# A change to a kernel

A Trainium2 kernel in raw Bass. Each change is traced through the code before it is run; then its result is given, and at the end why.

## The inputs

The reference program's inputs, by name, type and shape:

~~~text
L0_attn_x: float32 [4, 512, 128]
L0_attn_Wq: float32 [128, 128]
L0_attn_bq: float32 [128]
L0_attn_Wk: float32 [128, 128]
L0_attn_bk: float32 [128]
L0_attn_Wv: float32 [128, 128]
L0_attn_bv: float32 [128]
L0_attn_Wo: float32 [128, 128]
L0_attn_bo: float32 [128]
L0_attn_rel_key: float32 [256, 8]
L0_ffn_w_gate: int32 [384, 128]
L0_ffn_w_up: int32 [384, 128]
L0_ffn_w_down: int32 [128, 384]
L1_attn_qW: float32 [4, 32, 32]
L1_attn_qb: float32 [4, 32]
L1_attn_kW: float32 [4, 32, 32]
L1_attn_kb: float32 [4, 32]
L1_attn_vW: float32 [4, 32, 32]
L1_attn_vb: float32 [4, 32]
L1_attn_oW: float32 [4, 32, 32]
L1_attn_ob: float32 [4, 32]
L1_attn_J: float32 [128]
L1_ffn_gate_w: float32 [8, 128]
L1_ffn_w1: float32 [512, 8, 128]
L1_ffn_b1: float32 [8, 512]
L1_ffn_w2: float32 [128, 8, 512]
L1_ffn_b2: float32 [8, 128]
~~~

## The kernel

This version passes the check below. Parts that the changes do not touch are left out, as marked.

~~~python
import numpy as np
import concourse.bass as bass
from concourse import mybir
from contextlib import ExitStack
class Signal:
    def __init__(self, sem, per):
        self.sem, self.per = sem, per
    def at(self, batch, n):
        return batch * self.per + n
def build_sandwich(nc, X, Wq, bq, Wk, bk, Wv, bv, Wo, bo, rel_key, w_gate, w_up, w_down,
                   qW, qb, kW, kb, vW, vb, oW, ob, J, gate_w, w1, b1, w2, b2, out):
    f32, f32r, i32, u32 = mybir.dt.float32, mybir.dt.float32r, mybir.dt.int32, mybir.dt.uint32
    ALU = mybir.AluOpType
    ACT = mybir.ActivationFunctionType
    AXX = mybir.AxisListType.X
    B, S, E = X.shape
    P = 128
    T = S // P
    NREL, D = rel_key.shape
    H = E // D
    OCT = 2
    HO = H // OCT
    QB = 8
    QS = 2 * QB
    NST = S // QS
    SPT = P // QS
    BPT = P // QB
    RR = QB * D
    HID = w_gate.shape[0]
    FT = HID // P
    NF, NE, _ = w1.shape
    MF = NF // P
    GH = 4
    HG = H // GH
    GR = GH * D
    KC = S // P
    NCH = HG * KC * GH
    QD = E // 4
    SCALE = float(D) ** -0.5
    DEQ = 1.0 / 127.0
    LN_EPS, QN_EPS = 1e-5, 1e-6
    MASKED = -1e30
    TWO_PI = 2.0 * np.pi
    GELU_C, GELU_S = 0.044715, float(np.sqrt(2.0 / np.pi))
    NB = 4
    UP_BANKS, DOWN_BANKS = (0, 5), (6, 7)
    NUP = len(UP_BANKS)
    SLOTS = 2 * GH
    NT = (2 * S + NE * (P - 1)) // P
    ROWS = NT * P
    assert HO * D == RR == 64 and HO == QB and E == P
    AM, QV, QS_BANK, B7 = 4, 5, 6, 7
    FILLS = {"H": (2, 4, 6, 8, 10),
             "F": (0, 5, 7, 9, 11, 13, 15, 17, 19, 25, 27, 29, 31, 33, 35), "N": (0, 2, 7, 9, 14)}
    RANKED = 14
    LAST = B - 1
    BY_GELU = LAST - 1
    NX = NT + 4
    def plan(quat_first=False):
        SL = 2 * NST
        other = [[] for _ in range((B + 2) * SL)]
        def put(r, first, stage, b, n, every=1):
            if 0 <= b < B:
                for k in range(n):
                    other[r * SL + first + k * every].append((stage, b))
        for r in range(B + 2):
# ... lines 67 to 75 left out
            if a < B:
# ... lines 77 to 79 left out
                put(r, 38 + late, "F", f, 12)
            else:
                put(r, 8, "F", f, 5)
                put(r, 16, "F", f, 20)
# ... lines 84 to 96 left out
                put(r, 59, "N", 1, 15)
                put(r, 30, "X", 0, NX, 2)
            if q - 1 == 2:
                put(r, 10, "N", 2, 5)
                put(r, 18, "N", 2, 15)
                put(r, 17, "X", 1, NX, 2)
                put(r, 33, "C", 0, 4, 3)
                put(r, 50, "C", 0, 4)
        for stage in "HHIHHIHHRHHIHHHH":
            yield (stage, 0)
        for r in range(B + 2):
            a, q = r, r - 2
            if a < B:
                yield ("A", a)
            for s in range(SL):
                now = [("A", a)] if a < B else []
                quat = [("Q", q)] if 0 <= q < B else []
                yield from quat + now if quat_first else now + quat
                yield from other[r * SL + s]
        yield from [("Q", LAST)] * 5
        for k in range(RANKED):
            yield ("N", LAST)
            if 2 <= k <= 6 or k >= RANKED - 2:
                yield ("X", LAST - 1)
        for k in range(NE):
            yield ("D", LAST)
            yield from [("X", LAST - 1)] * (3, 3, 3, 3, 0, 0, 0, 0)[k]
            yield from [("C", LAST - 2)] * (2, 2, 2, 2, 0, 0, 0, 0)[k]
            yield from [("C", LAST - 1)] * (0, 0, 0, 0, 0, 4, 2, 2)[k]
        yield ("D", LAST)
    TURNS = {"H": (2,), "F": (5, 25), "N": (7,)}
    fill_no, turn_no, met, scattered_by = {}, {}, {}, {}
    for stage, b in plan():
        piece = met.get((stage, b), 0)
        met[stage, b] = piece + 1
        if piece in FILLS.get(stage, ()):
            fill_no[stage, b, piece] = len(fill_no)
        if piece in TURNS.get(stage, ()):
            turn_no[stage, b, piece] = len(turn_no)
            if stage == "N" and b < LAST:
                scattered_by[len(turn_no)] = b + 1
    PREP = [("gate_up", 0), ("gate_up", 1), ("down", 2), ("small", None)]
    PREP += [(kind, e) for e in range(NE) for kind in ("w1", "w2")]
    NPREP = len(PREP)
    def take(stages, quat_first=False):
        begun = {}
        for stage, b in plan(quat_first):
            if stage in stages:
                if (stage, b) not in begun:
                    begun[stage, b] = stages[stage](b)
                next(begun[stage, b], None)
    ctx = ExitStack()
    with ctx:
        nc.disable_value_cache = True
        def sb(name, shape, dt=f32):
            return ctx.enter_context(nc.sbuf_tensor(name, shape, dt))
        def sem(name):
            return ctx.enter_context(nc.semaphore(name))
        ident = sb("ident", [P, P])
        ones = sb("ones", [1, P])
        eighth_mask = sb("eighth_mask", [P, QB])
        ahead_mask = sb("ahead_mask", [P, QS])
        ahead_pick = sb("ahead_pick", [P, 2, QB, HO])
        same_part = sb("same_part", [P, P])
        signs = sb("signs", [P, 4])
        eps_col = sb("eps_col", [P, 1])
# ... lines 163 to 176 left out
        rel_in = sb("rel_in", [P, NREL // P, D])
        wgT = sb("wgT", [P, HID])
        wuT = sb("wuT", [P, HID])
        wdT = sb("wdT", [P, FT, P])
        w_quat = sb("w_quat", [P, 4, 4, QD])
# ... lines 182 to 199 left out
        xnT = sb("xnT", [P, S])
# ... lines 201 to 207 left out
        with ExitStack() as shared:
            b1_two = shared.enter_context(nc.sbuf_tensor("b1_two", [P, NE, P], f32r))
            b1_pick = shared.enter_context(nc.sbuf_tensor("b1_pick", [P, MF * P], f32r))
            b1_tile = shared.enter_context(nc.sbuf_tensor("b1_tile", [P, 4, P], f32r))
# ... lines 212 to 218 left out
        hid = sb("hid", [P, FT, S])
# ... lines 220 to 243 left out
        with ExitStack() as shared:
            k_parts = shared.enter_context(nc.sbuf_tensor("k_parts", [P, HG, S], f32r))
            q_heads = shared.enter_context(nc.sbuf_tensor("q_heads", [P, 2, GH, S], f32r))
# ... lines 247 to 252 left out
        def part(n):
            taken[0] += n
            return space[:, taken[0] - n:taken[0]]
# ... lines 256 to 270 left out
        k_dram, q_dram = [[nc.dram_tensor(f"{n}_parts_{b}", [H, 4, D, S], f32, kind="Internal").ap() for b in range(B)]
                          for n in "kq"]
        q_nat_dram = [nc.dram_tensor(f"q_by_token_{b}", [T, BPT, QB, OCT * D, HO], f32, kind="Internal").ap()
                      for b in range(B)]
        x_dram = [nc.dram_tensor(f"x_by_expert_{b}", [ROWS, P], f32, kind="Internal").ap() for b in range(LAST)]
        y_dram = [nc.dram_tensor(f"y_by_expert_{b}", [ROWS, P], f32, kind="Internal").ap() for b in range(LAST)]
# ... lines 277 to 288 left out
        before, all_ones = head_T[:, 0:P], head_T[:, P:2 * P]
# ... lines 290 to 298 left out
        ps = ctx.enter_context(nc.psum_tensor("ps", [P, 8, 512], f32))
# ... lines 300 to 314 left out
        wf_ready = sem("wf_ready")
        prep_ps = sem("prep_ps")
        prep_act, prep_dve = sem("prep_act"), sem("prep_dve")
        qb_ready = sem("qb_ready")
        signs_done = sem("signs_done")
        j_ready = sem("j_ready")
        bias_ps = sem("bias_ps")
        bias_ready = sem("bias_ready")
        pick_ready = sem("pick_ready")
        heads_zero = sem("heads_zero")
        b7_full = sem("b7_full")
        b7_free = sem("b7_free")
        dve_chain = sem("dve_chain")
        act_chain = sem("act_chain")
        xn_ready = sem("xn_ready")
        qwide_ready = Signal(sem("qwide_ready"), T)
        q_nat_out = Signal(sem("q_nat_out"), 16)
        probs_zero = Signal(sem("probs_zero"), 2)
        scores_ready = Signal(sem("scores_ready"), NST)
        max_ready = Signal(sem("max_ready"), NST)
        exp_ready = Signal(sem("exp_ready"), OCT * NST)
        pT_ps = Signal(sem("pT_ps"), OCT * NST)
        pT_first = Signal(sem("pT_first"), NST)
        pT_second = Signal(sem("pT_second"), NST)
        av_ps = Signal(sem("av_ps"), T)
        outT_ready = Signal(sem("outT_ready"), T)
        turned_ps = Signal(sem("turned_ps"), T)
        attn_ready = Signal(sem("attn_ready"), T)
        attnT_ps = Signal(sem("attnT_ps"), T)
        attnT_ready = Signal(sem("attnT_ready"), T)
        ge_ready = Signal(sem("ge_ready"), FT)
        qnorm_ready = Signal(sem("qnorm_ready"), 2)
        k_half_ready = Signal(sem("k_half_ready"), 1)
        q_half_ready = Signal(sem("q_half_ready"), 1)
        k_out, q_out = [Signal(sem(f"{n}_out"), 16 * 4) for n in "kq"]
        k_spread = [Signal(sem(f"k_spread{hg}"), 16) for hg in range(HG)]
        q_spread = [Signal(sem(f"q_spread{hg}"), 16 * GH) for hg in range(HG)]
        s2_ready = Signal(sem("s2_ready"), NCH)
        e2_ready = Signal(sem("e2_ready"), NCH)
        av2_ps = Signal(sem("av2_ps"), HG * KC)
        outT2_ready = Signal(sem("outT2_ready"), HG)
        turned2_ps = Signal(sem("turned2_ps"), HG)
        attn2_ready = Signal(sem("attn2_ready"), HG)
        router_in = Signal(sem("router_in"), 1)
        router_exp = Signal(sem("router_exp"), 1)
        gates_ready = Signal(sem("gates_ready"), 1)
        gatesT_ps = Signal(sem("gatesT_ps"), 1)
        gatesT_ready = Signal(sem("gatesT_ready"), 1)
        accb_ps = Signal(sem("accb_ps"), 1)
        acc_ready = Signal(sem("acc_ready"), 1)
        moe_h_ps = Signal(sem("moe_h_ps"), NE * MF)
        moe_h_ready = Signal(sem("moe_h_ready"), NE * MF)
        moe_y_ps = Signal(sem("moe_y_ps"), NE)
        moe_y_used = Signal(sem("moe_y_used"), NE)
        x_final = Signal(sem("x_final"), 1)
        x_stored = Signal(sem("x_stored"), 16)
        ranked_in = Signal(sem("ranked_in"), 1)
        rows_ready = Signal(sem("rows_ready"), 1)
        tiles_ready = Signal(sem("tiles_ready"), 1)
        scattered = Signal(sem("scattered"), 16 * 2 * T)
        rows_zero = sem("rows_zero")
# ... lines 376 to 390 left out
        y_stored = [sem(f"y_stored{k}") for k in range(2)]
        y_gathered = [sem(f"y_gathered{b}") for b in range(LAST)]
        MATS = [qW, kW, vW, oW]
        QBIAS = [qb, kb, vb, ob]
        def quat_banks(b):
            return [QS_BANK] if b + 2 < B else [QS_BANK, 0]
        block = ctx.enter_context(nc.Block())
        @block.sync
        def _(sp):
# ... lines 400 to 422 left out
            def spread_k(b, hg):
                if b:
                    sp.wait_ge(s2_ready.sem, s2_ready.at(b - 1, (hg + 1) * GH * KC))
                sp.dma_start(k_parts[:, hg, :].bitcast(f32),
                             k_dram[b][hg * GH:(hg + 1) * GH].rearrange("g c d s -> (g c d) s")
                             ).then_inc(k_spread[hg].sem, 16)
            def spread_q(b, hg):
                if b * HG + hg >= 2:
                    sp.wait_ge(s2_ready.sem, s2_ready.at(b, (hg - 1) * GH * KC))
                for g in range(GH):
                    sp.dma_start(q_heads[g * GR:(g + 1) * GR, hg % 2, g, :].bitcast(f32),
                                 q_dram[b][hg * GH + g].rearrange("c d s -> (c d) s")).then_inc(q_spread[hg].sem, 16)
            def head(b):
                for _ in range(5):
                    yield
                sp.wait_ge(b7_free, fill_no["H", b, 4] + 1)
                sp.dma_start(q_nat_dram[b].rearrange("t n i e c -> (n i) t (e c)"), q_nat[:]).then_inc(q_nat_out.sem, 16)
                yield
            def relative(b):
                if b == 0:
                    sp.wait_ge(q_rel_zero, 1)
                sp.wait_ge(q_nat_out.sem, q_nat_out.at(b + 1, 0))
                for t in range(T):
                    if b * T + t >= 2:
                        sp.wait_ge(scores_ready.sem, scores_ready.at(b, SPT * (t - 1)))
                    for i in range(QB):
                        sp.dma_start(q_rel[i:P:QB, t % 2, :, i, :],
                                     q_nat_dram[b][t, :, i, :, :].rearrange("n e c -> e n c")).then_inc(q_rel_in[t % 2], 16)
                    yield
# ... lines 452 to 473 left out
            def spread(b):
                if b == 0:
                    sp.wait_ge(rows_zero, 16 * LAST)
                sp.wait_ge(k_half_ready.sem, k_half_ready.at(b, 1))
                for c in range(4):
# ... lines 479 to 492 left out
            def quat(b):
                for hg in range(2, HG):
                    for _ in range(17 if hg == 2 else GH * KC):
                        yield
                    spread_q(b, hg)
                yield
# ... lines 499 to 506 left out
                def load(j):
                    if b * NT + j >= 3:
                        sp.wait_ge(xT_ps.sem, xT_ps.at(b, j - 2))
                    sp.dma_start(xg[:, j % 3, :], x_dram[b][j * P:(j + 1) * P, :]).then_inc(xg_in[j % 3], 16)
# ... lines 511 to 521 left out
            def store(b):
                sp.wait_ge(x_final.sem, b + 1)
                sp.dma_start(out[b].rearrange("(t p) e -> p t e", p=P), x_all[:, b, :, :]
                             ).then_inc(x_stored.sem, 16)
            def sums(b):
                for _ in range(T + 3):
                    yield
                store(b)
                yield
            def all_experts(b):
                for _ in range(NE):
                    yield
                store(b)
                yield
# ... lines 536 to 539 left out
        def _(pool):
            done = [0]
            def step(ins):
                done[0] += 1
                ins.then_inc(pool_step, 1)
                pool.wait_ge(pool_step, done[0])
# ... lines 546 to 582 left out
            def relative(b):
                for t in range(T):
                    pool.wait_ge(b7_free, fill_no["H", b, 6] + 1)
                    if b * T + t >= 2:
                        pool.wait_ge(scores_ready.sem, scores_ready.at(b, SPT * (t - 1)))
                    pool.tensor_tensor(
                        out=q_wide[:, t % 2, :, :, :],
                        in0=qT[:, t * P:(t + 1) * P].rearrange("p (n i) -> p n i", i=QB)
                        .unsqueeze(3).broadcast_to([P, BPT, QB, HO]),
                        in1=eighth_mask[:].unsqueeze(1).unsqueeze(1).broadcast_to([P, BPT, QB, HO]),
                        op=ALU.mult).then_inc(qwide_ready.sem, 1)
                    yield
            def attention(b):
                if b >= 1:
                    pool.wait_ge(pT_ps.sem, pT_ps.at(b, 0))
                pool.memset(probs[:, :, 0:P], 0.0).then_inc(probs_zero.sem, 1)
                pool.memset(probs[:, :, P:S], 0.0).then_inc(probs_zero.sem, 1)
                yield
            def weights(b):
                for _ in range(45):
                    yield
                pool.wait_ge(prep_dve, NPREP // 2)
                pool.wait_ge(prep_act, (NPREP + 1) // 2)
                pool.wait_ge(toep_dma, 16 * QB)
                pool.memset(q_heads[:].bitcast(f32), 0.0).then_inc(heads_zero, 1)
            def norm(b):
                for _ in range(2):
                    yield
                if b == 0:
                    pool.wait_ge(b7_free, fill_no["H", LAST, 10] + 1)
                    pool.memset(all_ones, 1.0)
                    step(pool.memset(before, 1.0))
# ... lines 615 to 663 left out
            def sums(b):
                for k in range(2):
                    pool.wait_ge(y_stored[k], 16 * (((b + 1) * NT + 1 - k) // 2))
                if b >= 2:
                    pool.wait_ge(x_final.sem, b - 1)
                for t in range(T):
                    for k in range(2):
                        pool.indirect_dma_start(
                            y_got[b % 2][:, t, k, :], None, y_dram[b],
                            bass.IndirectOffsetOnAxis(ap=row_no[:, b, t, k:k + 1], axis=0)
                        ).then_inc(y_gathered[b], 16)
                    yield
            take({"R": relative, "A": attention, "W": weights, "N": norm, "X": by_expert, "C": sums})
        def turned_bank(b, n, o):
            return (QV, QS_BANK)[o] if b < 2 else 2 * (n % 2) + o
        def copy_pT(eng, copy, o, done, b, n):
            eng.wait_ge(pT_ps.sem, pT_ps.at(b, OCT * n + o + 1))
            t, c = n // SPT, n // SPT + 1
            if n % SPT == 0 and b * T + t >= 1:
                eng.wait_ge(av_ps.sem, av_ps.at(b, t))
            copy(probsT[:, o, 0:c, :, (n % SPT) * QB:(n % SPT + 1) * QB].rearrange("p c (z h) i -> p (c z) h i", z=2),
                 ps[:, turned_bank(b, n, o), 0:c * P].rearrange("p (k i h) -> p k h i", i=QB, h=HO)
                 ).then_inc(done.sem, 1)
# ... lines 687 to 703 left out
        def _(act):
            def copy(o, i):
                return nc.scalar.activation(o, i, ACT.Copy)
            chain = [0]
            def step(ins):
                chain[0] += 1
                ins.then_inc(act_chain, 1)
                act.wait_ge(act_chain, chain[0])
# ... lines 712 to 715 left out
            def distances(b):
                def shift(places):
                    for i in places:
                        c = S - QB - NREL + 1 + i
                        act.dma_start(toep[i:P:QB, c:c + NREL], rel_rows[i:P:QB, :]).then_inc(toep_dma, 16)
# ... lines 721 to 729 left out
                yield
            def full(stage, b, piece):
                act.wait_ge(b7_full, fill_no[stage, b, piece] + 1)
            bank7 = ps[:, B7, :]
            def head(b):
                for _ in range(3):
                    yield
                full("H", b, 2)
                copy(head_T[:], bank7).then_inc(b7_free, 1)
                yield
                yield
# ... lines 741 to 743 left out
                if b >= 1:
                    act.wait_ge(qwide_ready.sem, qwide_ready.at(b, 0))
                nc.scalar.activation(qT[:], bank7, ACT.Identity, bias=q_bias[:]).then_inc(b7_free, 1)
                yield
                yield
                full("H", b, 8)
                nc.scalar.activation(kT_two[:, b % 2, :], bank7, ACT.Identity, bias=k_bias[:])
                nc.scalar.activation(kT_far_two[:, b % 2, :], bank7, ACT.Identity, bias=far_bias[:]
                                     ).then_inc(b7_free, 1)
                yield
                yield
# ... lines 755 to 757 left out
                copy(v_two[:, b % 2, :, :, 0:D], bank7.rearrange("p (t h d) -> p t h d", t=T, d=D)
                     ).then_inc(b7_free, 1)
                yield
            def weights(b):
                for k in range(NPREP):
                    yield
                    if k % 2 == 0:
                        prep_copy(act, copy, k, prep_act)
                    yield
                yield
                act.wait_ge(bias_ps, 1)
                copy(qbias_col[:], bank7[:, 1:4])
                nc.scalar.mul(j_bias[:], bank7[:, 0:1], 0.1 / E).then_inc(bias_ready, 1)
                yield
            def attention(b):
                def exps(n):
                    act.wait_ge(max_ready.sem, max_ready.at(b, n + 1))
                    if n % SPT == 0:
                        act.wait_ge(probs_zero.sem, probs_zero.at(b, 1 if n == 0 else 2))
                    L = QS * (n + 1)
                    for o in range(OCT):
                        k = 2 * (n % 2) + o
                        if n >= 2:
                            act.wait_ge(pT_ps.sem, pT_ps.at(b, OCT * (n - 2) + o + 1))
                        nc.scalar.activation(probs[:, k, 0:L], ps[:, k, 0:L], ACT.Exp,
                                             bias=neg_max[:, n % 4, o:o + 1]).then_inc(exp_ready.sem, 1)
# ... lines 784 to 798 left out
            def copy_attnT(b, t):
                act.wait_ge(attnT_ps.sem, attnT_ps.at(b, t + 1))
                copy(attnT[:, t * P:(t + 1) * P].rearrange("p (n z i) -> p z n i", z=2, i=QB),
                     ps[:, AM, 0:P].rearrange("p (z n i) -> p z n i", z=2, i=QB)
                     ).then_inc(attnT_ready.sem, 1)
            def ffn(b):
                for _ in range(6):
                    yield
                full("F", b, 5)
                copy(xnT[:], bank7).then_inc(b7_free, 1)
                yield
                nc.scalar.preload_act_table_set("exp_and_others")
                for f in range(FT):
                    yield
                    full("F", b, 7 + 4 * f)
                    if f == 0 and b >= 1:
                        act.wait_ge(q_half_ready.sem, q_half_ready.at(b, 0))
                    nc.scalar.activation(hid[:, f, :], bank7, ACT.Tanh, scale=0.5).then_inc(ge_ready.sem, 1)
                    yield
                    yield
# ... lines 819 to 821 left out
                full("F", b, 25)
                copy(xnT[:], bank7).then_inc(b7_free, 1)
                yield
                nc.scalar.preload_act_table_set("natural_log_exp_and_others")
                for w in range(2):
# ... lines 827 to 831 left out
                    nc.scalar.activation(lin_sq, bank7, ACT.Square, bias=qbias_col[:, 1 - w:2 - w]
                                         ).then_inc(b7_free, 1)
                    yield
                    yield
                    full("F", b, 29 + 4 * w)
                    nc.scalar.activation(lin_sq, bank7, ACT.Ln, bias=eps_col[:]).then_inc(b7_free, 1)
                    act.wait_ge(b7_free, fill_no["F", b, 29 + 4 * w] + 1)
                    nc.scalar.activation(lin_sq, lin_sq, ACT.Exp, scale=-0.5).then_inc(qnorm_ready.sem, 1)
                    yield
                yield
                full("F", b, 35)
                copy(v2_two[:, b % 2, :, :, 0:D], bank7.rearrange("p (t h d) -> p t h d", t=T, d=D)
                     ).then_inc(b7_free, 1)
                yield
            def quat(b):
                banks = quat_banks(b)
                for i in range(NCH):
                    act.wait_ge(s2_ready.sem, s2_ready.at(b, i + 1))
                    if b * NCH + i >= SLOTS:
                        act.wait_ge(av2_ps.sem, av2_ps.at(b, i // GH - 1))
                    nc.scalar.activation(head_probs[:, i % SLOTS, :], ps[:, banks[i % len(banks)], :], ACT.Exp,
                                         bias=j_bias[:]).then_inc(e2_ready.sem, 1)
                    yield
            def norm(b):
# ... lines 856 to 858 left out
                full("N", b, 0)
                copy(attnT2, bank7).then_inc(b7_free, 1)
                for _ in range(7):
                    yield
                full("N", b, 7)
                copy(xnT[:], bank7).then_inc(b7_free, 1)
                if b == LAST:
                    nc.scalar.preload_act_table_set("exp_and_others")
# ... lines 867 to 915 left out
        def _(dve):
            chain = [0]
            def step(ins):
                chain[0] += 1
                ins.then_inc(dve_chain, 1)
                dve.wait_ge(dve_chain, chain[0])
            def full(stage, b, piece):
                dve.wait_ge(b7_full, fill_no[stage, b, piece] + 1)
            bank7 = ps[:, B7, :]
            def copy(o, i):
                return nc.vector.tensor_copy(o, i)
# ... lines 927 to 933 left out
            def distances(b):
# ... lines 935 to 937 left out
                BIG = 1.5 * 2.0 ** 23
                c1 = 6.28125
                c2 = float(np.float32(TWO_PI - c1))
                PI_IN = float(np.nextafter(np.float32(np.pi), np.float32(0)))
# ... lines 942 to 950 left out
            def carry_wait():
                return copy(spare[:, 0:1], ident[:, 0:1])
            def spread_of(src, mv):
                for t in range(T):
                    last = nc.vector.bn_stats(stats[:, t, :], src[:, t, :])
                step(last)
                carried = carry_wait()
                for t in range(T):
                    last = nc.vector.bn_aggr(mv[:, t, :], stats[:, t, :])
                step(last)
                return carried
# ... lines 962 to 978 left out
            def spread_xn(x, no):
                if no in scattered_by:
                    dve.wait_ge(scattered.sem, scattered.at(scattered_by[no], 0))
                for t in range(T):
                    nc.vector.tensor_scalar(xn[:, t, :], x[:, t, :], moments[:, t, 0:1], rstd[:, t:t + 1],
                                            ALU.subtract, ALU.mult).then_inc(xn_ready, 1)
            def add_normed(x, y, no, free):
# ... lines 986 to 995 left out
                if free:
                    carried.then_inc(b7_free, 1)
                yield
                root_of(moments, rstd[:])
# ... lines 1000 to 1005 left out
            def token_tiles(bank):
                return ps[:, bank, :].rearrange("p (t e) -> p t e", t=T)
            def head(b):
                dve.wait_ge(ld_x, 16 * (1 if b == 0 else B))
                spread_of(x_all[:, b, :, :], moments)
                yield
# ... lines 1012 to 1023 left out
                nc.vector.scalar_tensor_tensor(
                    out=q_nat[:], in0=token_tiles(B7), scalar=SCALE, op0=ALU.mult, op1=ALU.add,
                    in1=q_bias_nat[:].rearrange("p o d c -> p (o d c)").unsqueeze(1).broadcast_to([P, T, P])
                    ).then_inc(b7_free, 1)
                yield
            SIGN = {0: "+---", 1: "+++-", 2: "+-++", 3: "++-+"}
# ... lines 1030 to 1070 left out
            def copy_outT(b, t):
                dve.wait_ge(av_ps.sem, av_ps.at(b, t + 1))
                copy(outT[:], ps[:, AM, :]).then_inc(outT_ready.sem, 1)
            def divide(bank, dst, slots):
                o = ps[:, bank, :].rearrange("p (k g r) -> p k g r", k=4, g=GH)
                step(nc.vector.reciprocal(slots, o[:, :, :, D]))
                return nc.vector.tensor_tensor(out=dst, in0=o[:, :, :, 0:D],
                                               in1=slots.unsqueeze(3).broadcast_to([P, 4, GH, D]), op=ALU.mult)
            def divide_tile(b, t):
                dve.wait_ge(turned_ps.sem, turned_ps.at(b, t + 1))
                divide(AM, attn[:].rearrange("p (k g d) -> p k g d", g=GH, d=D),
                       den[:].rearrange("p (k g) -> p k g", g=GH)).then_inc(attn_ready.sem, 1)
            def attention(b):
                def maxima(n):
                    dve.wait_ge(scores_ready.sem, scores_ready.at(b, n + 1))
                    if b * NST + n >= 4:
                        dve.wait_ge(exp_ready.sem, exp_ready.at(b, OCT * (n - 3)))
                    k = 2 * (n % 2)
                    nc.vector.tensor_reduce(neg_max[:, n % 4, :], ps[:, k:k + OCT, 0:QS * (n + 1)],
                                            axis=AXX, op=ALU.max, negate=True).then_inc(max_ready.sem, 1)
                maxima(0)
                yield
                for n in range(NST):
                    if n + 1 < NST:
                        maxima(n + 1)
                    yield
                    if n >= SPT and n % SPT == 0:
                        copy_outT(b, n // SPT - 1)
                    if n >= SPT and n % SPT == 1:
                        divide_tile(b, n // SPT - 1)
                    yield
                yield
                copy_outT(b, T - 1)
                yield
                yield
                divide_tile(b, T - 1)
                yield
            def ffn(b):
                x = x_all[:, b, :, :]
                yield
                full("F", b, 0)
                yield from add_normed(x, token_tiles(B7), turn_no["F", b, 5], True)
                yield
                yield
                for f in range(FT):
                    yield
                    dve.wait_ge(ge_ready.sem, ge_ready.at(b, f + 1))
                    nc.vector.scalar_tensor_tensor(out=hid[:, f, :], in0=hid[:, f, :], scalar=1.0,
                                                   in1=bank7, op0=ALU.add, op1=ALU.mult).then_inc(b7_free, 1)
                    yield
                    yield
                    full("F", b, 9 + 4 * f)
                    nc.vector.scalar_tensor_tensor(out=hid[:, f, :], in0=hid[:, f, :], scalar=0.5,
                                                   in1=bank7, op0=ALU.mult, op1=ALU.mult).then_inc(b7_free, 1)
                    yield
                yield
                yield
                full("F", b, 19)
                yield from add_normed(x, token_tiles(B7), turn_no["F", b, 25], True)
                yield
                for _ in range(5):
                    yield
                for w, (half, done) in enumerate(((k_half, k_half_ready), (q_half, q_half_ready))):
                    dve.wait_ge(qnorm_ready.sem, qnorm_ready.at(b, w + 1))
                    if b >= 1:
                        sent = (k_out, q_out)[w]
                        dve.wait_ge(sent.sem, sent.at(b, 0))
                    step(nc.vector.scalar_tensor_tensor(out=lin, in0=lin, scalar=(1.0, SCALE)[w], in1=lin_sq,
                                                        op0=ALU.mult, op1=ALU.mult))
                    step(copy(half[:, 0, :], lin))
                    nc.vector.tensor_tensor(out=half[:, 1, :], in0=lin, in1=half[:, 0, :].bitcast(f32),
                                            op=ALU.subtract).then_inc(done.sem, 1)
                    for _ in range(4):
                        yield
            def quat(b):
                for hg in range(HG):
                    for _ in range(18 if hg == 0 else 14):
                        yield
                    dve.wait_ge(av2_ps.sem, av2_ps.at(b, KC * (hg + 1)))
                    copy(outT2, ps[:, QV, :]).then_inc(outT2_ready.sem, 1)
                    yield
                    yield
                    if hg == 0 and b >= 1:
                        full("N", b - 1, 0)
                    dve.wait_ge(turned2_ps.sem, turned2_ps.at(b, hg + 1))
                    divide(QV, attn2.rearrange("p t (k g d) -> p t k g d", g=GH, d=D)[:, :, hg, :, :],
                           den2[:]).then_inc(attn2_ready.sem, 1)
            def norm(b):
                x = x_all[:, b, :, :]
                for _ in range(3):
                    yield
                full("N", b, 2)
                yield from add_normed(x, token_tiles(B7), turn_no["N", b, 7], True)
                for _ in range(3):
                    yield
                full("N", b, 9)
                lg = bank7[:, 0:T * NE].rearrange("p (t e) -> p t e", t=T)
                def per_token(a):
                    return a.broadcast_to([P, T, NE])
                step(nc.vector.tensor_reduce(router_s[:, :, 0], lg, axis=AXX, op=ALU.max, negate=True))
                nc.vector.tensor_tensor(out=router[:], in0=lg, in1=per_token(router_s[:, :, 0:1]), op=ALU.add
# ... lines 1172 to 1177 left out
                step(nc.vector.tensor_tensor(out=router[:], in0=router_e[:], in1=per_token(router_s[:, :, 0:1]),
                                             op=ALU.mult))
                carry_wait().then_inc(b7_free, 1)
                for t in range(T):
                    last = nc.vector.max(top8[:, t, :], router[:, t, :])
# ... lines 1183 to 1223 left out
                step(nc.vector.tensor_tensor(out=gates2[:], in0=gates2[:], in1=rank, op=ALU.mult))
                nc.vector.tensor_reduce(row_f[:, :, 0], gates[:], axis=AXX, op=ALU.add).then_inc(b7_free, 1)
                step(nc.vector.tensor_reduce(row_f[:, :, 1], gates2[:], axis=AXX, op=ALU.add))
                nc.vector.tensor_copy(row_no[:, b, :, :], row_f[:]).then_inc(rows_ready.sem, 1)
# ... lines 1228 to 1274 left out
            def finish(x, y, part_y):
                spread_of(y, moments)
                yield
                root_of(moments, rstd[:])
                for t in range(T):
                    last = nc.vector.tensor_scalar(part_y[:, t, :], y[:, t, :], moments[:, t, 0:1],
                                                   rstd[:, t:t + 1], ALU.subtract, ALU.mult)
                step(last)
                nc.vector.tensor_tensor(out=x, in0=x, in1=part_y, op=ALU.add).then_inc(x_final.sem, 1)
# ... lines 1284 to 1319 left out
        def _(pe):
# ... lines 1321 to 1323 left out
            row = qbias_row.rearrange("a m c o -> a m (c o)")
            def fill(stage, b, piece):
                if fill_no[stage, b, piece]:
                    pe.wait_ge(b7_free, fill_no[stage, b, piece])
            def turn(bank, no):
                for t in range(T):
                    pe.wait_ge(xn_ready, T * no + t + 1)
                    last = nc.tensor.transpose(ps[:, bank, t * P:(t + 1) * P], xn[:, t, :], ident[:])
                return last
            def project(bank, w, which, src):
                mm(ps[:, bank, :], bias_pick[:], bias_hl[:, which, :].unsqueeze(1).broadcast_to([P, T, P]),
                   start=True, stop=False, skip_group_check=True)
                for t in range(T):
                    last = mm(ps[:, bank, t * P:(t + 1) * P], src[:, t * P:(t + 1) * P], w,
                              start=False, stop=True, skip_group_check=True)
                return last
# ... lines 1340 to 1344 left out
            def head(b):
# ... lines 1346 to 1348 left out
                if b == 1:
                    pe.wait_ge(pick_ready, 2)
                turn(B7, turn_no["H", b, 2]).then_inc(b7_full, 1)
                yield
                yield
# ... lines 1354 to 1357 left out
                for t in range(T):
                    last = mm(bank7[:, t * P:(t + 1) * P], head_T[:, t * P:(t + 1) * P], by_distance,
                              start=True, stop=True)
                last.then_inc(b7_full, 1)
                yield
                yield
                fill("H", b, 6)
                mm(bank7, w_qkvo[:, 0, :], head_T[:], start=True, stop=True).then_inc(b7_full, 1)
                yield
                yield
                fill("H", b, 8)
                mm(bank7, w_qkvo[:, 1, :], head_T[:], start=True, stop=True).then_inc(b7_full, 1)
                yield
                yield
                fill("H", b, 10)
                for t in range(T):
                    last = mm(bank7[:, t * P:(t + 1) * P], head_T[:, t * P:(t + 1) * P], w_qkvo[:, 2, :],
                              start=True, stop=True)
                last.then_inc(b7_full, 1)
                yield
            def weights(b):
                pe.wait_ge(wf_ready, 1)
                pe.wait_ge(b7_free, fill_no["H", b, 10] + 1)
                for k, (kind, a) in enumerate(PREP):
                    if kind == "small":
# ... lines 1383 to 1425 left out
            def scores(b, n):
# ... lines 1427 to 1433 left out
                L = QS * (n + 1)
# ... lines 1435 to 1481 left out
            def turn_out(bank, src):
                for k in range(4):
                    last = nc.tensor.transpose(ps[:, bank, k * P:(k + 1) * P], src[:, k * P:(k + 1) * P], ident[:])
                return last
            def attention(b):
                def turn_tile(t):
                    pe.wait_ge(outT_ready.sem, outT_ready.at(b, t + 1))
                    turn_out(AM, outT).then_inc(turned_ps.sem, 1)
                def attn_T(t):
                    pe.wait_ge(attn_ready.sem, attn_ready.at(b, t + 1))
                    nc.tensor.transpose(ps[:, AM, 0:P], attn[:], ident[:]).then_inc(attnT_ps.sem, 1)
                if b == 0:
                    pe.wait_ge(consts_ready, 1)
                    pe.wait_ge(toep_dma, 16 * QB)
                pe.wait_ge(b7_free, fill_no["H", b, 10] + 1)
                scores(b, 0)
                scores(b, 1)
                yield
                for n in range(NST):
                    t = n // SPT - 1
                    if t >= 0 and n % SPT == 0:
                        weigh_values(b, t)
                    transpose_probs(b, n)
# ... lines 1505 to 1507 left out
                        if n % SPT == 2:
                            attn_T(t)
                    yield
                    if n + 2 < NST:
                        scores(b, n + 2)
                    yield
                weigh_values(b, T - 1)
                yield
                yield
                turn_tile(T - 1)
                yield
                yield
                attn_T(T - 1)
                yield
                yield
            def ffn(b):
                fill("F", b, 0)
                if b == 0:
                    pe.wait_ge(pick_ready, 2)
                    pe.wait_ge(prep_act, NPREP // 2)
                    pe.wait_ge(prep_dve, NPREP // 2)
                pe.wait_ge(attnT_ready.sem, attnT_ready.at(b, T))
                project(B7, w_qkvo[:, 3, :], 0, attnT).then_inc(b7_full, 1)
                for _ in range(5):
                    yield
                fill("F", b, 5)
                turn(B7, turn_no["F", b, 5]).then_inc(b7_full, 1)
                yield
                yield
                for f in range(FT):
                    for piece, w in ((7, wgT), (9, wuT)):
                        fill("F", b, piece + 4 * f)
                        mm(bank7, w[:, f * P:(f + 1) * P], xnT[:], start=True, stop=True).then_inc(b7_full, 1)
                        yield
                        yield
                fill("F", b, 19)
                for t in range(T):
                    for f in range(FT):
                        last = mm(bank7[:, t * P:(t + 1) * P], hid[:, f, t * P:(t + 1) * P], wdT[:, f, :],
                                  start=(f == 0), stop=(f == FT - 1))
                    if t == 1:
                        yield
                last.then_inc(b7_full, 1)
                for _ in range(5):
                    yield
                fill("F", b, 25)
                turn(B7, turn_no["F", b, 25]).then_inc(b7_full, 1)
                yield
                yield
                for piece, w in ((27, 1), (31, 0)):
                    fill("F", b, piece)
                    mm(bank7, wq2[:, w, :], xnT[:], start=True, stop=True).then_inc(b7_full, 1)
                    yield
                    yield
                    fill("F", b, piece + 2)
                    mm(bank7, same_part[:], lin_sq, start=True, stop=True).then_inc(b7_full, 1)
                    yield
                    yield
                fill("F", b, 35)
                for t in range(T):
                    last = mm(bank7[:, t * P:(t + 1) * P], xnT[:, t * P:(t + 1) * P], wq2[:, 2, :],
                              start=True, stop=True)
                last.then_inc(b7_full, 1)
                yield
            def quat(b):
                banks = quat_banks(b)
                R = len(banks)
                pe.wait_ge(b7_free, fill_no["F", b, 35] + 1)
                if b >= 1:
                    pe.wait_ge(e2_ready.sem, e2_ready.at(b, 0))
# ... lines 1578 to 1580 left out
                for i in range(NCH + 5):
                    hg, kc, g = i // (KC * GH), i // GH % KC, i % GH
                    if i < NCH:
# ... lines 1584 to 1588 left out
                        mm(ps[:, banks[i % R], :], k_parts[:, hg, kc * P:(kc + 1) * P], q_heads[:, hg % 2, g, :],
                           start=True, stop=True).then_inc(s2_ready.sem, 1)
                    if 5 <= i < NCH + 5 and i % GH == 1:
                        values(b, (i - 5) // GH)
                    if i >= 19 and (i - 19) % (KC * GH) == 0:
# ... lines 1594 to 1596 left out
            def values(b, j):
                hg, kc = j // KC, j % KC
                pe.wait_ge(e2_ready.sem, e2_ready.at(b, GH * (j + 1)))
                if kc == 0 and b + hg:
                    pe.wait_ge(attn2_ready.sem, attn2_ready.at(b, hg))
                for g in range(GH):
                    last = mm(ps[32 * g:32 * g + D + 1, QV, :], v2_two[:, b % 2, kc, hg * GH + g, :],
                              head_probs[:, (GH * j + g) % SLOTS, :], start=(kc == 0), stop=(kc == KC - 1))
                last.then_inc(av2_ps.sem, 1)
            def norm(b):
                fill("N", b, 0)
                pe.wait_ge(attn2_ready.sem, attn2_ready.at(b, HG))
                for t in range(T):
                    last = nc.tensor.transpose(bank7[:, t * P:(t + 1) * P], attn2[:, t, :], ident[:])
                last.then_inc(b7_full, 1)
                yield
                yield
                fill("N", b, 2)
                project(B7, wq2[:, 3, :], 1, attnT2).then_inc(b7_full, 1)
                for _ in range(5):
                    yield
                fill("N", b, 7)
                turn(B7, turn_no["N", b, 7]).then_inc(b7_full, 1)
                yield
                yield
                fill("N", b, 9)
                for t in range(T):
                    last = mm(bank7[:, t * NE:(t + 1) * NE], xnT[:, t * P:(t + 1) * P], gateT[:],
                              start=True, stop=True)
                last.then_inc(b7_full, 1)
                for _ in range(5):
                    yield
# ... lines 1629 to 1634 left out
                for u in range(T):
                    last = mm(bank7[:, (u + 1) * NE:(T + 1) * NE], all_ones,
                              both[:, u, :].unsqueeze(1).broadcast_to([P, T - u, NE]),
                              start=False, stop=(u == T - 1), skip_group_check=True)
                last.then_inc(b7_full, 1)
                yield
            def by_expert(b):
# ... lines 1642 to 1676 left out
            def all_experts(b):
                def up(e):
                    for m in range(MF):
                        n = e * MF + m
                        if n >= NUP:
                            pe.wait_ge(moe_h_ready.sem, n - NUP + 1)
                        mm(ps[:, UP_BANKS[n % NUP], :], w1T[:, e, m * P:(m + 1) * P], xnT[:], start=True, stop=True
                           ).then_inc(moe_h_ps.sem, 1)
                def down(e):
                    pe.wait_ge(moe_h_ready.sem, (e + 1) * MF)
                    if e == 1:
                        pe.wait_ge(acc_ready.sem, 1)
                    if e >= 2:
                        pe.wait_ge(moe_y_used.sem, e - 1)
                    for t in range(T):
                        for m in range(MF):
                            last = mm(ps[:, DOWN_BANKS[e % 2], t * P:(t + 1) * P],
                                      moe_h[:, e % 2, m, t * P:(t + 1) * P], w2T[:, m, e, :],
                                      start=(m == 0), stop=(m == MF - 1))
                    last.then_inc(moe_y_ps.sem, 1)
                pe.wait_ge(e2_ready.sem, e2_ready.at(B, 0))
                pe.wait_ge(attn2_ready.sem, attn2_ready.at(B, 0))
                up(0)
                pe.wait_ge(b7_free, fill_no["N", LAST, 9] + 1)
                pe.wait_ge(gates_ready.sem, 1)
                for t in range(T):
# ... lines 1703 to 1717 left out
_INS = ['L0_attn_x', 'L0_attn_Wq', 'L0_attn_bq', 'L0_attn_Wk', 'L0_attn_bk', 'L0_attn_Wv', 'L0_attn_bv',
# ... lines 1719 to 1721 left out
def kernel(**inputs):
# ... lines 1723 to 1728 left out
    for name in _INS:
        a = _np.ascontiguousarray(inputs[name])
        arrays[f"in_{name}_dram"] = a
        args.append(nc.dram_tensor(f"in_{name}_dram", a.shape, _mybir.dt.from_np(a.dtype), kind="ExternalInput").ap())
    shape = _np.shape(inputs['L0_attn_x'])
    o = nc.dram_tensor("out_dram", shape, _mybir.dt.float32, kind="ExternalOutput").ap()
# ... lines 1735 to 1738 left out
~~~

## The check

Each version is built for the chip and then run in the instruction-level simulator with its race detector on. The run must end, and the outputs must be finite and agree with the reference within bounds. A version can fail by a data race, a semaphore race, a deadlock, NaN or inf, wrong values, a read of memory that it has not written, or a refusal by the build. The simulator fills memory that was never written with NaN and refuses most reads of bytes that still belong to an earlier tile.

## Change 1, to the kernel above

~~~diff
--- before.py
+++ after.py
@@ -124,12 +124,15 @@
             yield from [("C", LAST - 2)] * (2, 2, 2, 2, 0, 0, 0, 0)[k]
             yield from [("C", LAST - 1)] * (0, 0, 0, 0, 0, 4, 2, 2)[k]
         yield ("D", LAST)
+    UP_APART = 1
+    def up_apart(stage, b, piece):
+        return stage == "F" and b == LAST and piece in (9, 13, 17)
     TURNS = {"H": (2,), "F": (5, 25), "N": (7,)}
     fill_no, turn_no, met, scattered_by = {}, {}, {}, {}
     for stage, b in plan():
         piece = met.get((stage, b), 0)
         met[stage, b] = piece + 1
-        if piece in FILLS.get(stage, ()):
+        if piece in FILLS.get(stage, ()) and not up_apart(stage, b, piece):
             fill_no[stage, b, piece] = len(fill_no)
         if piece in TURNS.get(stage, ()):
             turn_no[stage, b, piece] = len(turn_no)
@@ -342,6 +345,7 @@
         attn_ready = Signal(sem("attn_ready"), T)
         attnT_ps = Signal(sem("attnT_ps"), T)
         attnT_ready = Signal(sem("attnT_ready"), T)
+        up_apart_ps, up_apart_used = sem("up_apart_ps"), sem("up_apart_used")
         ge_ready = Signal(sem("ge_ready"), FT)
         qnorm_ready = Signal(sem("qnorm_ready"), 2)
         k_half_ready = Signal(sem("k_half_ready"), 1)
@@ -1119,9 +1123,16 @@
                                                    in1=bank7, op0=ALU.add, op1=ALU.mult).then_inc(b7_free, 1)
                     yield
                     yield
-                    full("F", b, 9 + 4 * f)
-                    nc.vector.scalar_tensor_tensor(out=hid[:, f, :], in0=hid[:, f, :], scalar=0.5,
-                                                   in1=bank7, op0=ALU.mult, op1=ALU.mult).then_inc(b7_free, 1)
+                    if b < LAST:
+                        full("F", b, 9 + 4 * f)
+                        nc.vector.scalar_tensor_tensor(out=hid[:, f, :], in0=hid[:, f, :], scalar=0.5,
+                                                       in1=bank7, op0=ALU.mult, op1=ALU.mult).then_inc(b7_free, 1)
+                    else:
+                        dve.wait_ge(b7_free, fill_no["F", b, 7 + 4 * f] + 1)
+                        dve.wait_ge(up_apart_ps, f + 1)
+                        nc.vector.scalar_tensor_tensor(out=hid[:, f, :], in0=hid[:, f, :], scalar=0.5,
+                                                       in1=ps[:, UP_APART, :], op0=ALU.mult, op1=ALU.mult
+                                                       ).then_inc(up_apart_used, 1)
                     yield
                 yield
                 yield
@@ -1535,12 +1546,23 @@
                 yield
                 yield
                 for f in range(FT):
-                    for piece, w in ((7, wgT), (9, wuT)):
-                        fill("F", b, piece + 4 * f)
-                        mm(bank7, w[:, f * P:(f + 1) * P], xnT[:], start=True, stop=True).then_inc(b7_full, 1)
-                        yield
-                        yield
+                    fill("F", b, 7 + 4 * f)
+                    mm(bank7, wgT[:, f * P:(f + 1) * P], xnT[:], start=True, stop=True).then_inc(b7_full, 1)
+                    yield
+                    yield
+                    if b < LAST:
+                        fill("F", b, 9 + 4 * f)
+                        mm(bank7, wuT[:, f * P:(f + 1) * P], xnT[:], start=True, stop=True).then_inc(b7_full, 1)
+                    else:
+                        if f:
+                            pe.wait_ge(up_apart_used, f)
+                        mm(ps[:, UP_APART, :], wuT[:, f * P:(f + 1) * P], xnT[:], start=True, stop=True
+                           ).then_inc(up_apart_ps, 1)
+                    yield
+                    yield
                 fill("F", b, 19)
+                if b == LAST:
+                    pe.wait_ge(up_apart_used, FT)
                 for t in range(T):
                     for f in range(FT):
                         last = mm(bank7[:, t * P:(t + 1) * P], hid[:, f, t * P:(t + 1) * P], wdT[:, f, :],
~~~

### Trace

1. Hunks in order. (a) Adds `UP_APART = 1` and `up_apart`, and drops the F pieces 9, 13, 17 of batch LAST from `fill_no`. (b) Adds semaphores `up_apart_ps` and `up_apart_used`. (c) DVE `ffn`: for LAST the second product reads PSUM bank 1, waits on `b7_free` and `up_apart_ps`, and increments `up_apart_used` instead of `b7_free`. (d) PE `ffn`: the gate/up loop is unrolled; for LAST the up matmul goes to bank 1, and the down product first waits on `up_apart_used`.

2. Numbers. `FILLS["F"]` holds 7, 9, 11, 13, 15, 17 and then 19, so 7+4f and 9+4f give FT = 3. The list (9, 13, 17) is therefore exactly 9+4f for f = 0, 1, 2. The tail uses LAST-2 for C and the plan names X for 0 and 1 and N for 2, which fits B = 4 and LAST = 3. T = 4 follows from a bank of 512 columns carrying T tiles of 128, so S = 512, NST = 32, SL = 64.

3. Do the bank 7 counts still balance? Each removed number had one `b7_full` increment on PE, one `b7_free` increment on DVE, one `fill` and one `full`. For LAST all four are gone: the `else` branches contain neither `fill`, `full`, a `b7_full` increment nor a `b7_free` increment. For b < 3 the old text remains. If fill 7 has number x, then 11 is x+1 when nothing of another stage lies between. PE fills x after `b7_free >= x`; DVE frees it at `in1=bank7 ... then_inc(b7_free, 1)`, giving x+1; the fill of piece 11 waits for x+1. Piece 15 and then 19 go the same way. Printed references by key use 5, 7+4f, 19, 25, 29+4w, 35 and others, never a dropped one for LAST. ACT's `full("F", b, 7 + 4 * f)` looks up a surviving key. The count agrees.

4. Does the DVE keep its own read-after-write on `hid[:, f, :]`? The first product writes it in place and the second reads it. Formerly `full(9)` implied it, because PE's fill 9 waited for the free of 7. Now `dve.wait_ge(b7_free, fill_no["F", b, 7 + 4 * f] + 1)` waits for that very instruction's increment. The Vector page of the Trainium skill says that the drain does not make such a read safe and a semaphore does; this wait is that semaphore.

5. Can another increment meet that wait? Every fill n on PE waits for `b7_free >= n`, so the increment from n to n+1 can come only from the user of fill n. The value fill_no+1 is reached by the DVE product alone. Nobody clears the semaphore in the printed lines. The wait has one meaning.

6. Bank 1 handshake by hand. f=0: PE writes bank 1 without a wait, `up_apart_ps` = 1; DVE waits for 1, reads, `up_apart_used` = 1. f=1: PE waits for used >= 1, writes, ps = 2; DVE waits for 2, used = 2. f=2: PE waits for 2, writes, ps = 3; DVE waits for 3, used = 3. Down: PE waits for used >= 3. Each semaphore has one incrementing engine and no batch other than LAST touches it, so starting from zero is right. PE's write and DVE's read of bank 1 alternate, leaving no bank collision there.

7. Is bank 1 free of earlier users at f=0? Attention uses banks 0 to 3: scores at `k = 2 * (n % 2)`, and for b >= 2 `turned_bank` returns 2*(n%2)+o, so bank 1 holds transposed probs that `copy_pT` reads for o=1. Batch 3 is the last attention. PE's `ffn` starts with `attnT_ready.at(b, T)`, which follows `attnT_ps`, `attn_ready`, `turned_ps`, `outT_ready` and `av_ps` for the last tile. The values product consumes `probsT` for both o; `weigh_values` is partly left out, but it must already be ordered after the copies it reads. Those copies are the last reads of bank 1, and the exps came before the transposes through `exp_ready`. The first write is ordered behind them.

8. Who else uses bank 1 while F of batch 3 runs? In r = 4 there is no A. `quat_banks(2)` is [6, 0]; QV is 5; N uses bank 7; the weights stage lies in the first rounds. `all_experts` uses 0, 5, 6, 7 in its printed part and comes later. The candidate is `by_expert`, whose banks are left out. It is placed by `put(r, 30, "X", 0, NX, 2)`, apparently with q-1 == 1, that is r = 4. F of batch 3 takes `put(r, 16, "F", f, 20)`: piece 5 at slot 16, piece 17 at slot 28, piece 19 at slot 30. The F puts stand earlier in `plan`, so in slot 30 F piece 19 precedes X piece 0. PE piece 19 contains `pe.wait_ge(up_apart_used, FT)`, so any X matmul in bank 1 is issued after DVE's third read. Even if X uses bank 1, PE's writes are behind the handshake.

9. Data for the moved matmul: `xnT` and `wuT`. The gate matmul before it on PE already waited through `fill("F", b, 7)` for the piece-5 free, which is ACT's `copy(xnT[:], bank7)`. The up matmul is later in the same PE order. The next writer of `xnT` in F waits for `full(25)`, posted by a PE transpose after the up matmuls; the tensor engine page states that matmuls complete in program order. Reads of `xnT` remain protected.

10. Down product: it reads all of `hid`. Formerly fill 19 waited for the free of 17. Now fill 19 alone proves DVE's products only through the gate product of f=2; the added wait for `up_apart_used >= 3` proves the three second products, DVE finishing in order and each also having its own increment. Closed for both slices and bank 7.

11. Could the waits form a cycle? PE's wait at piece 13 needs DVE's product of f=0, reached at DVE piece 10, and that needs only PE pieces 7 and 9 and ACT's tanh at piece 8. PE's wait at 19 needs DVE piece 18, which needs PE piece 17. All point backward in the plan, and the old fills at 11 and 19 demanded the same DVE work no later. PE does not block earlier than before.

12. Legality. `scalar_tensor_tensor` has `hid` in SBUF and one PSUM tensor input, within the one-PSUM-input rule. The matmul output is 512 fp32 in one bank with start and stop set. Two semaphores are added; the complete total cannot be formed as lines 300 to 314 and 376 to 390 are left out. `fill`, `full` and the new names are defined before use.

13. Weighing. No fault is found. The riskiest access is PE's write to bank 1 beside unseen `by_expert` banks and after attention; it is closed by `attnT_ready.at(b, T)` in front and `pe.wait_ge(up_apart_used, FT)` behind. The forecast is a pass, with the residue on unseen lines.

Verdict before the run: it passes the check (chance of passing: 88 in 100).

### Result

The version passed the check. It also gave the right result on a Trainium2 chip.

## Why change 1 passed

A near version failed with a data race:

~~~text
RaceCondition: Single-core race (core 0)
READ(hid) without proper synchronization with prior op WRITE(hid) which is DVE instruction #783, but this READ is only synchronized with DVE instructions through #782.
Prior Instruction I-6696 : DVE TensorScalarPtr wait:S[ge_ready]>=11 out=[dt.float32@hid_set+512:[[1536, 128], [1, 512]]] in=[dt.float32@hid_set+512:[[1536, 128], [1, 512]], 1, dt.float32@ps_set+3584:[[4096, 128], [1, 512]]] op0=AluOpType.add reverse0=False op1=AluOpType.mult reverse1=False apply_transpose=False is_tensor_scalar_addr=False is_scalar_tensor_tensor=True is_tensor_tensor_scan=False negate_second_output=False  update:S[b7_free]++1
[cut]
~~~

From that version to this one:

~~~diff
--- before.py
+++ after.py
@@ -1129,4 +1129,5 @@
                                                        in1=bank7, op0=ALU.mult, op1=ALU.mult).then_inc(b7_free, 1)
                     else:
+                        dve.wait_ge(b7_free, fill_no["F", b, 7 + 4 * f] + 1)
                         dve.wait_ge(up_apart_ps, f + 1)
                         nc.vector.scalar_tensor_tensor(out=hid[:, f, :], in0=hid[:, f, :], scalar=0.5,
~~~

The easiest place to break is the in-place pair on `hid[:, f, :]` in the DVE `ffn`. The first product writes the slice; the second reads it. For `b < LAST`, `full("F", b, 9 + 4 * f)` orders them, since PE posts that fill only after `b7_free` counts the first product. With the up matmul in bank 1, `up_apart_ps` proves only PE's work and what PE had waited for, which does not include the first product of the same f. The added `dve.wait_ge(b7_free, fill_no["F", b, 7 + 4 * f] + 1)` waits for the first product's own increment.

The near version lacks exactly that line. Its message names the write: `ge_ready>=11` is 3·3+2, so b = 3, f = 1; `hid_set+512` is slice 1, and `ps_set+3584` is bank 7. It updates `b7_free`. The reader is cut off; likely it is the second product of f = 1, synchronized only through #782. Why f = 0 was not reported is not shown.

The deciding rule is on the skill's Vector page, and the message enforces it: the drain does not make a same-engine read-after-write safe, while a semaphore does. For the down product, `pe.wait_ge(up_apart_used, FT)` replaces the dropped fill's proof.

The trace in hindsight. The forecast was right. Step 4 decided it: it names the lost `full` and the new `b7_free` wait, the very line missing in the near version. No step that the verdict rests on proved false. Step 8's "In r = 4 there is no A" is too strong: the printed plan lines give batch 3 only 65 A pieces in r = 3, while PE reaches `weigh_values(b, T - 1)` in the 66th, so the tail of attention is placed by left-out lines, possibly in r = 4; step 7's wait on `attnT_ready.at(b, T)` covers it either way. The message confirms two sizes inferred in step 2: 1536 = 3·512 gives FT = 3, and 11 = 3·3+2 fits LAST = 3. Step 7 rested on left-out parts of `weigh_values` and `transpose_probs`; step 8 on left-out `plan` lines and the unseen banks of `by_expert`; step 11's "DVE piece 10" on the hidden yields of `add_normed`; step 12's semaphore total on left-out lines. The passing result settles bank 1's ownership and the waits for this run; the chip run gave the right values but does not by itself prove the ordering.

To carry over. When a matmul result moves to another PSUM bank with its own semaphore, check what the old bank's handshake also ordered, such as an in-place SBUF write and read on one Vector queue, and find the wait that now carries it.
